# A change to a kernel

A Trainium2 kernel in raw Bass. Each change is traced through the code before it is run; then its result is given, and at the end why.

## The inputs

From the reference program:

~~~python
kernel_name = 'mk_adaln_attn_ffn_d1_seqx_r4_2db937'
~~~

The reference program's inputs, by name, type and shape:

~~~text
x: float32 [32, 64, 1024]
cond_128: float32 [32, 128]
fside_S_0: float32 [64]
L0_cond_W0: float32 [128, 128]
L0_cond_b0: float32 [128]
L0_cond_W1: float32 [128, 128]
L0_cond_b1: float32 [128]
L0_cond_W2: float32 [128, 8]
L0_cond_b2: float32 [8]
L0_cond_weight: float32 [8, 64, 64, 1]
L0_cond_bias_k: float32 [8, 64]
L0_attn_w_attn: float32 [3072, 1024]
L0_attn_w_proj: float32 [1024, 1024]
L0_attn_adapter_wte: float32 [10, 1024]
L0_attn_gating: float32 [1]
L0_cond2_weight: float32 [64, 16, 9]
L0_cond2_c_weight: float32 [64, 128]
L0_ffn_W_base: float32 [1024, 1024]
L0_ffn_b_base: float32 [1024]
L0_ffn_W_router: float32 [8, 1024]
L0_ffn_A: float32 [8, 16, 1024]
L0_ffn_B: float32 [8, 1024, 16]
~~~

## The kernel

This version passes the check below. Parts that the changes do not touch are left out, as marked.

~~~python
from contextlib import ExitStack
import numpy as np
import concourse.bass as bass
from concourse import mybir
F32 = mybir.dt.float32
F32R = mybir.dt.float32r
U32 = mybir.dt.uint32
ALU = mybir.AluOpType
ACT = mybir.ActivationFunctionType
AX = mybir.AxisListType.X
ds = bass.ds
P = 128
NB, NC, L = 32, 64, 1024
TOK = NB * NC
HD = 32
GH = P // HD
NG = L // P
UT = 512
NU = TOK // UT
UB = UT // NC
UP = UB // 2
KC = L // P
NP = NB // 2
NA = 10
NE, RANK = 8, 16
NM = 8
OB = NC * NM // P
TAPS, CG = 9, 16
PH = 8
CONV = NC // CG
NF = L + NE * RANK + NE
SCALE = 1.0 / float(np.sqrt(HD))
ASCALE = 1.0 / float(np.sqrt(L))
LORA_SCALE = 32 / RANK
HALF_SWAP = [(i + HD // 2) % HD for i in range(HD)]
Q_, K_, V_ = 0, 1, 2
MLP_COLS = (NB, P, 1, P, 1, NM, NC)
MIX_COLS = (OB * NC, OB, P // NM)
DMA_RING = 1024
def wait(eng, sem, value):
    if not isinstance(value, int) or value > 0:
        eng.wait_ge(sem, value)
def split_passes(hi_l, lo_l, hi_r, lo_r):
    return ((hi_l, hi_r), (hi_l, lo_r), (lo_l, hi_r))
class Space:
    def __init__(self, nc, prefix, at):
        self.nc, self.prefix, self.at = nc, prefix, at
    def take(self, name, shape, dt=F32):
        t = self.nc.alloc_sbuf_tensor_at(f"{self.prefix}_{name}", shape, dt, offset=self.at)
        self.at += -(-int(np.prod(shape[1:])) * 4 // 32) * 32
        return t
def split_columns(t, widths):
    ends = np.cumsum(widths)
    return [t[:, int(e - w):int(e)] for w, e in zip(widths, ends)]
def mixing(nc, ctx, d, psum, z, z_f, ctx_dram, first_weights, at):
    wst, whi, wlo, whi_f, w_in, w_hi, w_lo = first_weights
    NX = UP
    DC = 3
    bank = [psum[:, 512 * i:512 * (i + 1)] for i in range(8)]
    sb = Space(nc, "m", at).take
    def sem(name):
        return ctx.enter_context(nc.semaphore(name))
# ... lines 63 to 106 left out
    NCONST = 4
    zbank = [bank[6 - 2 * j:8 - 2 * j] for j in range(NX)]
    agg_psum, aggb_psum = bank[2:4], bank[0:2]
    def turns(eng, turn, between=None):
        turn(0)
        if between:
            between()
        for it in range(1, NP // NX):
            turn(it)
# ... lines 116 to 133 left out
    def tensor(pe):
        pe.wait_ge(mlp_in, 16)
        pe.matmul(bank[0][:, 0:NB], w0, condT, start=True, stop=True).then_inc(mlp_mm, 1)
        pe.matmul(bank[1][0:NB, 2 * NB:2 * NB + NC], condT, cwT, start=True, stop=True).then_inc(ctx_mm, 1)
        pe.wait_ge(mlp_act, 1)
        pe.matmul(bank[0][:, 64:64 + NB], w1, h0[:], start=True, stop=True).then_inc(mlp_mm, 1)
        pe.wait_ge(mlp_act, 2)
        pe.wait_ge(consts, 16 * NCONST)
        pe.wait_ge(ones_set, 1)
        pe.matmul(bank[0][0:NB, 128:128 + NM], h1[:], w2, start=True, stop=False)
        pe.matmul(bank[0][0:NB, 128:128 + NM], ones[0:1, 0:NB], b2[:], start=False, stop=True).then_inc(mlp_mm, 1)
        pe.wait_ge(soft, 5)
        pe.matmul(bank[1][:, 0:NB], att_wide[:].rearrange("b o k -> b (o k)"), ident[:], start=True, stop=True
                  ).then_inc(att_turned, 1)
        pe.wait_ge(att_spread, 1)
        for n in range(OB):
# ... lines 150 to 153 left out
            if n % 2:
                mm.then_inc(agg_mm, 1)
        pe.wait_ge(bias_wide, 1)
        for n in range(OB):
            wait(pe, aggb_copied[n % 2], n // 2)
            pe.matmul(aggb_psum[n % 2][:], biask_wide[:, n, :], att_sel[:].rearrange("p b o i -> p (b o i)"),
                      start=True, stop=True).then_inc(aggb_mm, 1)
        pe.wait_ge(agg_copied, 4)
        def turn(it):
            for j in range(NX):
# ... lines 164 to 168 left out
                for c in range(KC):
                    mm = pe.matmul(zbank[j][c // 4][:, (c % 4) * P:(c % 4 + 1) * P],
                                   xbuf[j][:, c * P:(c + 1) * P],
                                   aggT[:, ds(it * NX + j, 1), :, :].rearrange("p a b o -> p (a b o)"),
                                   start=True, stop=True)
                mm.then_inc(z_mm[j], 1)
        turns(pe, turn)
    def z_place(z, it, j, part, c0, c1):
        return z[:, ds(it, 1), part, c0:c1, j * P:(j + 1) * P].rearrange("p a c t -> p (a c) t")
    def agg_copy(copy, q, b):
        return copy(aggT[NC * b:NC * (b + 1), :, b, 32 * q:32 * q + 32].rearrange("p b o -> p o b"),
                    agg_psum[q][NC * b:NC * (b + 1), :].rearrange("p (o b) -> p o b", b=NP))
    def bias_copy(copy, n):
        o = P // NM
        return copy(aggb[:].rearrange("p (i b o) -> p b o i", b=2, o=NC)[:, :, n * o:(n + 1) * o, :],
                    aggb_psum[n % 2][:].rearrange("p (b o i) -> p b o i", b=2, i=NP))
    def scalar(act):
# ... lines 186 to 192 left out
        for b in range(2):
            agg_copy(lambda o, i: act.activation(o, i, ACT.Copy), 0, b).then_inc(agg_copied, 1)
        for n in range(1, OB, 2):
            act.wait_ge(aggb_mm, n + 1)
            bias_copy(lambda o, i: act.activation(o, i, ACT.Copy), n).then_inc(aggb_copied[1], 1)
        def split_weights():
            act.wait_ge(w_in, 16)
            for x in (K_, Q_, V_):
                act.activation(whi[:, :, x, :], wst[:, :, x, :], ACT.Copy).then_inc(w_hi[x], 1)
        def turn(it):
            for j in range(NX):
                act.wait_ge(z_sum[j], it + 1)
                act.activation(z_place(z, it, j, 0, 0, KC), zt[j][:], ACT.Copy).then_inc(z_hi[j], 1)
        turns(act, turn, split_weights)
    def z_lo(eng, it, j, c0, c1):
        return eng.tensor_tensor(z_place(z, it, j, 1, c0, c1), zt[j][:, c0:c1, :], z_place(z_f, it, j, 0, c0, c1),
                                 ALU.subtract)
    def gpsimd(pool):
        pool.memset(aggT[:], 0.0).then_inc(cleared, 1)
        def turn(it):
            for j in range(NX):
                pool.wait_ge(z_hi[j], it + 1)
                z_lo(pool, it, j, DC, KC).then_inc(z_lo_pool[j], 1)
        turns(pool, turn)
    def vector(dve):
# ... lines 218 to 221 left out
        dve.wait_ge(ctx_mm, 1)
        dve.tensor_tensor(ctx_bias[:], bank[1][0:NB, 2 * NB:2 * NB + NC], fside[:], ALU.add).then_inc(ctx_set, 1)
        dve.wait_ge(mlp_mm, 3)
        dve.reduce_max(stat[:, 0:1], bank[0][0:NB, 128:128 + NM], AX).then_inc(soft, 1)
# ... lines 226 to 249 left out
        def split_weights(names):
            for x in names:
                dve.wait_ge(w_hi[x], 1)
                dve.tensor_tensor(wlo[:, :, x, :], wst[:, :, x, :], whi_f[:, :, x, :], ALU.subtract
                                  ).then_inc(w_lo[x], 1)
        def make_lo(it, j):
            dve.wait_ge(z_hi[j], it + 1)
            z_lo(dve, it, j, 0, DC).then_inc(z_lo_dve[j], 1)
# ... lines 258 to 277 left out
def program(nc, d, psum, z, zbase, y_dram, x1_dram, ctx_dram, weights, out):
    wst, whi, wlo, whi_f, w_in, w_hi, w_lo = weights
    bank = [psum[:, 512 * i:512 * (i + 1)] for i in range(8)]
    with ExitStack() as ctx:
        def sem(name):
            return ctx.enter_context(nc.semaphore(name))
        Z = 2 * KC * UT * 4
# ... lines 285 to 306 left out
        both = Space(nc, "", adapters.at)
# ... lines 308 to 325 left out
        vbd = sb("vbd", [P, UP, 2, 2, 2 * HD])
        prob = [sb(f"prob{t}", [P, 8, NC]) for t in range(2)]
        pT = [sb(f"pT{t}", [P, UP, P]) for t in range(2)]
# ... lines 329 to 342 left out
        ysb = sb("ysb", [P, UT])
# ... lines 344 to 363 left out
        NST = 3
        wf_raw = [raw0[:], raw1[:], raw2[:]]
        PL = 5
        WF_DVE = (2, 5, 7)
        bS, bPT, bY, bAD, bQ, bK, bV = bank[0:2], bank[2], bank[3], bank[4], bank[5], bank[6], bank[7]
        AKT, AVS = 2 * P, 3 * P
        AR = GH * NA
        bF, bC, bP, bT = psum[:, 0:3 * 512], psum[:, 3 * 512:5 * 512], psum[:, 5 * 512:7 * 512], psum[:, 7 * 512:8 * 512]
        CW = 388
        cuts = [(512 * i, CW * i, min(CW * (i + 1), NF)) for i in range(3)]
        HID = 512 * 2 + L - 2 * CW
# ... lines 375 to 378 left out
        mm_done = {Q_: sem("a_q_mm"), K_: sem("a_k_mm"), V_: sem("a_v_mm")}
        turned = {Q_: sem("a_q_turned"), K_: sem("a_k_turned")}
        rotated = {Q_: sem("a_q_rotated"), K_: sem("a_k_rotated")}
        rot_step = sem("a_rot_step")
        kbd_set = sem("a_kbd_set")
# ... lines 384 to 401 left out
        ainv = sem("a_ainv")
        agated = sem("a_agated")
        aprobs = sem("a_aprobs")
        a_tr = sem("a_a_tr")
        aT_copied = sem("a_aT_copied")
        akv_mm = sem("a_akv_mm")
        akv_copied = sem("a_akv_copied")
        avs_set = sem("a_avs_set")
        avh_set = sem("a_avh_set")
        aweighted = sem("a_aweighted")
        aprob_hi = sem("a_aprob_hi")
        ak_tr = sem("a_ak_tr")
        akbd_set = sem("a_akbd_set")
        avbd_set = sem("a_avbd_set")
        y_mm = sem("a_y_mm")
        y_copied = sem("a_y_copied")
        y_out = sem("a_y_out")
        NCONST, NCLEAR, NFCONST = 10, 5, 3
        fconsts = sem("f_consts")
        edges = sem("f_edges")
        wp_in = sem("f_wp_in")
        wp_hi = sem("f_wp_hi")
        wp_lo_pool = sem("f_wp_lo_pool")
        wp_lo_dve = sem("f_wp_lo_dve")
        wf_in = [sem(f"f_wf_in{i}") for i in range(NST)]
        wf_hi_set = sem("f_wf_hi")
        wf_lo_pool = sem("f_wf_lo_pool")
        wf_lo_dve = sem("f_wf_lo_dve")
        ctxb_in = sem("f_ctxb_in")
        y_in = sem("f_y_in")
        y_hi = sem("f_y_hi")
# ... lines 433 to 460 left out
            nc, ctx, d, psum, z, z[:, :, :, :, :].bitcast(F32), ctx_dram, weights, adapters_at)
        mix_sync, mix_gpsimd, mix_tensor, mix_scalar, mix_vector = parts
        def wait_z(eng, units):
            eng.wait_ge(z_lo_pool[UP - 1], units)
            eng.wait_ge(z_lo_dve[UP - 1], units)
        block = ctx.enter_context(nc.Block())
        def first(g, u):
            return isinstance(g, int) and g == 0 and u == 0
        def last(g):
            return isinstance(g, int) and g == NG - 1
        def refill(g, u):
            return u == NU - 1 and not last(g)
        def wf_lo_count(i):
            made = [k for k in range(i + 1) if (k in WF_DVE) == (i in WF_DVE)]
            return (wf_lo_dve if i in WF_DVE else wf_lo_pool), len(made)
        @block.sync
        def _(sp):
            mix_sync(sp)
            wait_z(sp, NU)
            for dst, src in ((wte, "wteT"), (cosT, "cos"), (sinT, "sin"), (mask, "mask"), (ident, "ident"),
                             (gate, "gate"), (asel, "asel"), (amask, "amask"), (afold, "afold"), (alow, "alow")):
                sp.dma_start(dst[:], d[src]).then_inc(consts, 16)
            for dst, src in ((iota, "iota"), (loraB, "loraB"), (toep, "toep")):
                sp.dma_start(dst[:], d[src]).then_inc(fconsts, 16)
            def store_y(g, u):
                sp.wait_ge(y_copied, NU * g + u + 1)
                sp.dma_start(y_dram[u * UP:(u + 1) * UP, :, ds(g, 1), :].rearrange("i p a t -> p i (a t)"),
                             ysb[:].rearrange("p (i t) -> p i t", i=UP)).then_inc(y_out, 16)
            def load_wf(i):
                if i >= NST:
                    sp.wait_ge(*wf_lo_count(i - NST))
                sp.dma_start(wf_raw[i % NST], d["wffnT"][i]).then_inc(wf_in[i % NST], 16)
            def load_y(p):
                wait(sp, y_lo, p)
                sp.dma_start(yst[:], y_dram[ds(p, 1)].rearrange("a p k t -> p (a k) t")).then_inc(y_in, 16)
            def load_x(p):
                wait(sp, x1_set, p)
                sp.dma_start(xt[:], d["x"][ds(p * 2, 2)].rearrange("b c l -> (b c) l")).then_inc(x_in, 16)
            def early(u):
                if u == 1:
                    sp.wait_ge(mm_done[V_], NU * (NG - 1) + 1)
                    for c in range(KC):
                        sp.dma_start(wp_raw[:, c, :], d["wprojT"][c]).then_inc(wp_in, 16)
                if u == NU - 1:
                    sp.wait_ge(wp_lo_pool, PL)
                    sp.wait_ge(y_out, 16 * (NU * (NG - 1) + 1))
                    load_y(0)
                    load_x(0)
                    sp.wait_ge(wp_lo_dve, KC - PL)
                    load_wf(0)
            def unit_step(g, u):
                if last(g):
                    early(u)
                if not first(g, u):
                    store_y(*((g, u - 1) if u else (g - 1, NU - 1)))
                if u == 2 and not last(g):
                    for x in (Q_, K_, V_):
                        sp.wait_ge(w_lo[x], g + 1)
                    sp.dma_start(wst[:], d["wqkvT"][ds(g + 1, 1)].rearrange("a p k x c -> p (a k) x c")
                                 ).then_inc(w_in, 16)
            def put_aside(p):
                sp.wait_ge(x1_set, p + 1)
                sp.dma_start(x1_dram[ds(p, 1)].rearrange("a t l -> (a t) l"), x1[:]).then_inc(x1_out, 16)
            def spread(p):
                sp.wait_ge(x1_out, 16 * (p + 1))
                wait(sp, conv_mm, 2 * p)
                for f in range(PH):
                    q, u = (f - TAPS // 2) % PH, int(f < TAPS // 2)
                    sp.dma_start(x8[CG * f:CG * (f + 1), :, u:u + L // PH],
                                 x1_dram[ds(p, 1)].rearrange("a (g c) (q m) -> (a c) g q m", c=CG, q=PH)[:, :, q, :]
                                 ).then_inc(x8_in, 16)
            def store_out(p):
                sp.wait_ge(out_set, p + 1)
                sp.dma_start(out[ds(p * 2, 2)].rearrange("b c l -> (b c) l"), osb[:]).then_inc(stored, 16)
            for n in range(NG * NU):
                unit_step(n // NU, n % NU)
            sp.wait_ge(scores, 2 * NG * NU)
            sp.wait_ge(ascores, NG * NU)
            for i in range(1, NST + 1):
                load_wf(i)
# ... lines 541 to 550 left out
            load_x(1)
            sp.wait_ge(y_out, 16 * NG * NU)
            sp.dma_start(bbase[:], d["bbase"]).then_inc(bbase_in, 16)
            load_y(2)
            put_aside(1)
            spread(1)
            def pair_step(p, ahead):
                if ahead >= 2:
                    load_x(p + 2)
                if ahead >= 3:
                    load_y(p + 3)
                store_out(p)
                if ahead >= 2:
                    put_aside(p + 2)
                    spread(p + 2)
# ... lines 566 to 569 left out
        def _(pool):
            mix_gpsimd(pool)
            wait_z(pool, NU)
            for t in (kbd, vbd, akbd):
                pool.memset(t[:], 0.0).then_inc(cleared, 1)
            for t in (wte2, aprob):
                pool.memset(t[:].bitcast(F32), 0.0).then_inc(cleared, 1)
            pool.wait_ge(mm_done[V_], NU * NG - 1)
            for c in range(PL):
                pool.wait_ge(wp_hi, c + 1)
                pool.tensor_tensor(wplo[:, c, :], wp_raw[:, c, :], wphi[:, c, :].bitcast(F32), ALU.subtract
                                   ).then_inc(wp_lo_pool, 1)
            for i in range(KC):
                if i not in WF_DVE:
                    pool.wait_ge(wf_hi_set, i + 1)
                    pool.tensor_tensor(wflo[:, i, :], wf_raw[i % NST], wfhi[:, i, :].bitcast(F32), ALU.subtract
                                       ).then_inc(wf_lo_pool, 1)
            pool.wait_ge(fconsts, 16 * NFCONST)
            def add_bias(p):
                pool.wait_ge(x1_set, p + 1)
                wait(pool, out_set, p)
                pool.tensor_tensor(x1b[:].rearrange("p (m q) -> p q m", q=PH), x1[:].rearrange("p (q m) -> p q m", q=PH),
                                   bbase[:].rearrange("p (m q) -> p q m", q=PH), ALU.add).then_inc(x1b_set, 1)
            def pair_step(p, ahead):
                if ahead >= 1:
                    add_bias(p + 1)
            pool.wait_ge(wf_lo_pool, KC - len(WF_DVE))
            pool.wait_ge(bbase_in, 16)
            add_bias(0)
            for p in range(NP):
                pair_step(p, min(3, NP - 1 - p))
        @block.tensor
        def _(pe):
            mix_tensor(pe)
            def attend_scores(m, groups):
                pe.wait_ge(rotated[Q_], m + 1)
                pe.wait_ge(kbd_set, m + 1)
                wait(pe, aT_copied, m)
                wait(pe, pT_copied, 2 * m)
                wait(pe, ashifted, m)
                pe.wait_ge(akbd_set, groups)
                pe.wait_ge(avs_set, groups)
                for i in range(UP):
                    for b in range(2):
                        mm = pe.matmul(bAD[NC * b:NC * (b + 1), i * GH * NA:(i + 1) * GH * NA],
                                       qr[:, (2 * i + b) * NC:(2 * i + b + 1) * NC],
                                       akbd[:].rearrange("p h a -> p (h a)"), start=True, stop=True)
                mm.then_inc(ascores, 1)
                for s in range(UP):
                    for b in range(2):
                        for t in range(2):
                            heads = slice(2 * HD * t, 2 * HD * (t + 1))
                            mm = pe.matmul(bS[t][NC * b:NC * b + NC, s * 2 * NC:(s + 1) * 2 * NC],
                                           qr[heads, (2 * s + b) * NC:(2 * s + b + 1) * NC],
                                           kbd[heads, 2 * s + b, :, :].rearrange("p h k -> p (h k)"),
                                           start=True, stop=True)
                            if s == UP - 1 and b == 1:
                                mm.then_inc(scores, 1)
            def attend_transposes(m):
                pe.wait_ge(aprobs, m + 1)
                for i in range(UP):
                    tr = pe.transpose(bS[0][:, i * P:(i + 1) * P], aprob[:, i, :].bitcast(F32),
                                      ident[:])
                tr.then_inc(a_tr, 1)
                wait(pe, pT_copied, 2 * m)
                for t, dst in ((0, bPT), (1, bS[1])):
                    pe.wait_ge(probs, 2 * m + t + 1)
                    for j in range(4):
                        tr = pe.transpose(dst[:, j * P:(j + 1) * P],
                                          prob[t][:, 2 * j:2 * j + 2, :].rearrange("p h k -> p (h k)"), ident[:])
                    tr.then_inc(p_tr, 1)
            def attend_values(m, groups):
                pe.wait_ge(aT_copied, m + 1)
                pe.wait_ge(avbd_set, groups)
                wait(pe, y_copied, m)
                pe.matmul(bY[:], avbd[:], aT[:], start=True, stop=True)
                pe.wait_ge(vbd_set, m + 1)
                pe.wait_ge(pT_copied, 2 * m + 2)
                for s in range(UP):
                    for b in range(2):
                        for hp in range(2):
                            mm = pe.matmul(bY[2 * HD * hp:2 * HD * (hp + 1), (2 * s + b) * NC:(2 * s + b + 1) * NC],
                                           vbd[:, s, b, hp, :], pT[hp][:, s, NC * b:NC * b + NC],
                                           start=False, stop=True, skip_group_check=True)
                mm.then_inc(y_mm, 1)
            def turn_adapter(g):
                pe.wait_ge(akv_copied, g + 1)
                pe.matmul(bAD[:, AVS:AVS + P], asel[:], akv[:, P:2 * P], start=True, stop=True)
                pe.matmul(bAD[:, AKT:AKT + NA], akv[:, 0:P], afold[:], start=True, stop=True).then_inc(ak_tr, 1)
            def project_qkv(x, dst, g, u):
                pe.wait_ge(w_lo[x], g + 1)
                for c in range(KC):
                    if x == V_ and u == 0 and c == KC // 2:
                        turn_adapter(g)
                    for i, (w, zs) in enumerate(split_passes(whi, wlo, z[:, u, 0, c, :], z[:, u, 1, c, :])):
                        mm = pe.matmul(dst, w[:, c, x, :], zs,
                                       start=(c == 0 and i == 0), stop=(c == KC - 1 and i == 2))
                mm.then_inc(mm_done[x], 1)
            def turn_values(m):
                pe.wait_ge(vT_copied, m + 1)
                for i in range(UP):
                    tr = pe.transpose(bV[:, i * P:(i + 1) * P], vT[:, i * P:(i + 1) * P], ident[:])
                tr.then_inc(v_tr, 1)
            def project_adapter(g, n):
                pe.wait_ge(wte_lo, 1)
                pe.wait_ge(w_lo[V_], g + 1)
                wait(pe, ashifted, n)
                for c in range(KC):
                    for i, w in enumerate((whi, wlo)):
                        mm = pe.matmul(bAD[:, 0:2 * P], wte2[:, c * 2 * NA:c * 2 * NA + P],
                                       w[:, c, K_:V_ + 1, :].rearrange("p x c -> p (x c)"),
                                       start=(c == 0 and i == 0), stop=(c == KC - 1 and i == 1))
                mm.then_inc(akv_mm, 1)
            def unit_step(g, u):
                n = NU * g + u
                groups = g + 1 if u else g
                att = not first(g, u)
                if isinstance(g, int) and g == 0:
                    wait_z(pe, u + 1 if u == 0 else NU)
                if not att:
                    for j in range(2):
                        pe.wait_ge(z_sum[j], NP // UP)
                if att:
                    attend_scores(n - 1, groups)
                    turn_values(n - 1)
                wait(pe, turned[K_], n)
                project_qkv(K_, bK, g, u)
                wait(pe, turned[Q_], n)
                project_qkv(Q_, bQ, g, u)
                if u == 0:
                    project_adapter(g, n)
                if att:
                    attend_transposes(n - 1)
                wait(pe, vbd_set, n)
                project_qkv(V_, bV, g, u)
                if att:
                    attend_values(n - 1, groups)
            def project_out(p, c0, c1):
                if c0 == 0:
                    pe.wait_ge(y_lo, p + 1)
                    wait(pe, x1_set, p)
                for c in range(c0, c1):
                    for i, (y, w) in enumerate(split_passes(yhi, ylo, wphi, wplo)):
                        for n in range(2):
                            mm = pe.matmul(bP[:, n * 512:(n + 1) * 512], y[:, c, :], w[:, c, n * 512:(n + 1) * 512],
                                           start=(c == 0 and i == 0), stop=(c == KC - 1 and i == 2))
                if c1 == KC:
                    mm.then_inc(proj_mm, 1)
            def convolve(p):
                pe.wait_ge(x8_in, 16 * PH * (p + 1))
                wait(pe, conv_set, 2 * p)
                for b in range(2):
                    for g in range(CONV):
                        for j in range(2):
                            o = 512 * b + P * g
                            mm = pe.matmul(bC[:, o:o + P], x8[:, CONV * b + g, j:j + P], toep[:, g, j, :],
                                           start=(j == 0), stop=(j == 1))
                    mm.then_inc(conv_mm, 1)
            def last_layer(p, columns, c):
                if isinstance(p, int) and p == 0:
                    pe.wait_ge(*wf_lo_count(c))
                if c == 0:
                    pe.wait_ge(c_lo, 2 * (p + 1))
                for i, (a, w) in enumerate(split_passes(chi, clo, wfhi, wflo)):
                    for k in columns:
                        if c == 0 and i == 0:
                            wait(pe, bank_free[k], p)
                        at, n0, n1 = cuts[k]
                        mm = pe.matmul(bF[:, at:at + n1 - n0], a[:, c, :], w[:, c, n0:n1],
                                       start=(c == 0 and i == 0), stop=(c == KC - 1 and i == 2))
                        if c == KC - 1 and i == 2 and k == 2:
                            mm.then_inc(hidden_mm, 1)
                        if c == KC - 1 and i == 2 and k == 1:
                            mm.then_inc(ffn_mm, 1)
            def turn_hidden(p):
                pe.wait_ge(hw_set, p + 1)
                wait(pe, hwT_set, p)
                pe.transpose(bT[:, 0:P], hw[:], ident[:]).then_inc(hw_tr, 1)
            def low_rank(p):
                if isinstance(p, int) and p == 0:
                    pe.wait_ge(lora_lo, 1)
                pe.wait_ge(hwT_set, p + 1)
                for k in (2, 0, 1):
                    at, n0, n1 = cuts[k]
                    n1 = min(n1, L)
                    for h, w in split_passes(hwThi, hwTlo, loraBhi, loraBlo):
                        mm = pe.matmul(bF[:, at:at + n1 - n0], h[:], w[:, n0:n1],
                                       start=False, stop=True, skip_group_check=True)
                    if k != 0:
                        mm.then_inc(lora_mm, 1)
            for n in range(NG * NU):
                unit_step(n // NU, n % NU)
            m = NG * NU - 1
            attend_scores(m, NG)
            turn_values(m)
            pe.wait_ge(turned[Q_], NG * NU)
            pe.wait_ge(turned[K_], NG * NU)
            pe.wait_ge(wp_lo_pool, PL)
            pe.wait_ge(wp_lo_dve, KC - PL)
            project_out(0, 0, KC)
            attend_transposes(m)
            attend_values(m, NG)
            project_out(1, 0, 6)
            pe.wait_ge(fconsts, 16 * NFCONST)
            pe.wait_ge(y_copied, NG * NU)
            pe.wait_ge(ashifted, NG * NU)
            pe.wait_ge(edges, 2)
            convolve(0)
            project_out(1, 6, KC)
            def pair_step(p, ahead):
                if ahead >= 2:
                    for c in range(KC):
                        last_layer(p, (2, 0, 1), c)
# ... lines 783 to 787 left out
                    project_out(p + 2, 5, KC)
                    return
                for k in (2, 0, 1):
                    if k == 1:
# ... lines 792 to 800 left out
        def _(act):
            mix_scalar(act)
            act.wait_ge(consts, 16 * NCONST)
            act.wait_ge(cleared, NCLEAR)
            act.activation(wte2_parts[:, :, 0, :], wte[:], ACT.Copy).then_inc(wte_hi, 1)
            def split_hi(x, g, n):
                act.wait_ge(w_in, 16 * g + 16)
                wait(act, mm_done[x], n)
                if x != Q_:
                    wait(act, akv_mm, g)
                act.activation(whi[:, :, x, :], wst[:, :, x, :], ACT.Copy).then_inc(w_hi[x], 1)
            def attend_exp(m):
                for t in range(2):
                    act.wait_ge(shifted, 2 * m + t + 1)
                    act.activation(prob[t][:], prob[t][:], ACT.Exp, scale=SCALE).then_inc(exped, 1)
                act.wait_ge(ashifted, m + 1)
                act.activation(atmp[:], atmp[:], ACT.Exp, scale=ASCALE).then_inc(aexped, 1)
            def attend_copies(m):
                act.wait_ge(a_tr, m + 1)
                wait(act, y_mm, m)
                act.activation(aT[:], bS[0][:], ACT.Copy).then_inc(aT_copied, 1)
                for t, src in ((0, bPT), (1, bS[1])):
                    act.wait_ge(p_tr, 2 * m + t + 1)
                    act.activation(pT[t][:].rearrange("p s q -> p (s q)"), src[:], ACT.Copy).then_inc(pT_copied, 1)
            def y_copy(m):
                act.wait_ge(y_mm, m + 1)
                wait(act, y_out, 16 * m)
                act.activation(ysb[:], bY[:], ACT.Copy).then_inc(y_copied, 1)
            def wproj_hi(c0, c1):
                for c in range(c0, c1):
                    act.wait_ge(mm_done[V_], NU * (NG - 1) + 2)
                    act.wait_ge(wp_in, 16 * KC)
                    act.activation(wphi[:, c, :], wp_raw[:, c, :], ACT.Copy).then_inc(wp_hi, 1)
            def wffn_hi(i0, i1):
                for i in range(i0, i1):
                    act.wait_ge(mm_done[V_], NU * NG)
                    act.wait_ge(wf_in[i % NST], 16 * (i // NST + 1))
                    act.activation(wfhi[:, i, :], wf_raw[i % NST], ACT.Copy).then_inc(wf_hi_set, 1)
            def split_y(p):
                act.wait_ge(y_in, 16 * (p + 1))
                wait(act, proj_mm, p)
                act.activation(yhi[:], yst[:], ACT.Copy).then_inc(y_hi, 1)
            def split_conv(p):
                wait(act, ffn_mm, p)
                for b in range(2):
                    act.wait_ge(conv_set, 2 * p + b + 1)
                    act.activation(chi[:, :, NC * b:NC * (b + 1)], ct[:, :, NC * b:NC * (b + 1)], ACT.Copy
                                   ).then_inc(c_hi, 1)
            def route_and_copy(p):
                act.wait_ge(route, ROUTE_EXP + ROUTE_ALL * p)
                act.activation(rs[:, 1:2], rs[:, 0:1], ACT.Exp).then_inc(route_exp, 1)
                act.wait_ge(hw_tr, p + 1)
                wait(act, lora_mm, 2 * p)
                act.activation(hwThi[:], bT[:, 0:P], ACT.Copy).then_inc(hwT_hi, 1)
            def unit_step(g, u):
                n = NU * g + u
                att = not first(g, u)
                if att:
                    attend_exp(n - 1)
                act.wait_ge(rotated[K_], n + 1)
                wait(act, scores, 2 * n)
                for h in range(GH):
                    cp = act.activation(kbd[HD * h:HD * (h + 1), :, h % 2, :],
                                        kr[HD * h:HD * (h + 1), :].rearrange("p (b k) -> p b k", k=NC), ACT.Copy)
                cp.then_inc(kbd_set, 1)
                if refill(g, u):
                    split_hi(K_, g + 1, n + 1)
                if u == 0:
                    act.wait_ge(akv_mm, g + 1)
                    wait(act, ak_tr, g)
                    act.activation(akv[:], bAD[0:2 * NA, 0:2 * P], ACT.Copy).then_inc(akv_copied, 1)
                if att:
                    attend_copies(n - 1)
                if last(g) and u == 2:
                    wproj_hi(0, 4)
                if last(g) and u == NU - 1:
                    split_y(0)
                if refill(g, u):
                    split_hi(Q_, g + 1, n + 1)
                if u == 0:
                    act.wait_ge(ak_tr, g + 1)
                    wait(act, ascores, n)
                    for h in range(GH):
                        cp = act.activation(akbd[HD * h:HD * (h + 1), h, :], bAD[HD * h:HD * (h + 1), AKT:AKT + NA],
                                            ACT.Copy)
                    cp.then_inc(akbd_set, 1)
                act.wait_ge(mm_done[V_], n + 1)
                wait(act, v_tr, n)
                act.activation(vT[:], bV[:], ACT.Copy).then_inc(vT_copied, 1)
                if refill(g, u):
                    split_hi(V_, g + 1, n + 1)
                if att:
                    y_copy(n - 1)
                act.wait_ge(v_tr, n + 1)
                wait(act, y_mm, n)
                for b in range(2):
                    for h in range(2):
                        cp = act.activation(
                            vbd[NC * h:NC * (h + 1), :, b, :, HD * h:HD * (h + 1)],
                            bV[NC * b:NC * (b + 1), :].rearrange("p (s a h e) -> p s a h e", s=UP, a=2, h=2)[:, :, :, h, :],
                            ACT.Copy)
                cp.then_inc(vbd_set, 1)
                if last(g) and u == 2:
                    wproj_hi(4, KC)
            for n in range(NG * NU):
                unit_step(n // NU, n % NU)
            wffn_hi(0, 1)
            m = NG * NU - 1
            attend_exp(m)
            wffn_hi(1, 4)
# ... lines 911 to 913 left out
            wffn_hi(4, KC - 1)
            act.wait_ge(y_out, 16 * NG * NU)
            act.wait_ge(fconsts, 16 * NFCONST)
            act.activation(loraBhi[:], loraB[:], ACT.Copy).then_inc(lora_hi, 1)
            wffn_hi(KC - 1, KC)
            split_conv(0)
            def pair_step(p, ahead):
                if ahead >= 2:
                    split_y(p + 2)
                route_and_copy(p)
                if ahead >= 1:
                    split_conv(p + 1)
# ... lines 926 to 928 left out
        def _(dve):
# ... lines 930 to 936 left out
            def split_lo(x, g, n):
                dve.wait_ge(w_hi[x], g + 1)
                wait(dve, mm_done[x], n)
                if x != Q_:
                    wait(dve, akv_mm, g)
                dve.tensor_tensor(wlo[:, :, x, :], wst[:, :, x, :], whi_f[:, :, x, :], ALU.subtract
                                  ).then_inc(w_lo[x], 1)
            def rotate(x, src, dst, n, used, count):
                tab = [t[:].rearrange("p (a k) -> p a k", a=1).broadcast_to([P, UB, NC]) for t in (cosT, sinT)]
                i = 0 if x == K_ else 2
                dve.wait_ge(mm_done[x], n + 1)
                wait(dve, rotated[Q_ if x == K_ else K_], n if x == K_ else n + 1)
                for s, c in used:
                    wait(dve, s, c)
                dve.tensor_tensor(dst[:].rearrange("p (b k) -> p b k", k=NC),
                                  src[:].rearrange("p (b k) -> p b k", k=NC), tab[0], ALU.mult).then_inc(rot_step, 1)
                dve.stream_shuffle(rot[:], src[:], HALF_SWAP).then_inc(turned[x], 1)
                dve.wait_ge(turned[x], n + 1)
                r = rot[:].rearrange("p (b k) -> p b k", k=NC)
                dve.tensor_tensor(r, r, tab[1], ALU.mult).then_inc(rot_step, 1)
                dve.wait_ge(rot_step, 4 * n + i + 2)
                dve.tensor_tensor(dst[:], dst[:], rot[:], ALU.add).then_inc(rotated[x], 1)
            def attend_softmax(m):
                maskb = mask[:].rearrange("p (a k) -> p a k", a=1).broadcast_to([P, 8, NC])
                def spread(t, k):
                    return stat[:, t, k, :].rearrange("p (a b) -> p a b", b=1).broadcast_to([P, 8, NC])
                def aspread(k):
                    return astat[:, k, :].rearrange("p (a b) -> p a b", b=1).broadcast_to([P, UP * GH, NA])
                for t in range(2):
                    dve.wait_ge(scores, 2 * m + t + 1)
                    wait(dve, p_tr, 2 * m)
                    dve.tensor_tensor(prob[t][:], bS[t][:].rearrange("p (a k) -> p a k", k=NC), maskb, ALU.add
                                      ).then_inc(masked, 1)
                    dve.wait_ge(masked, 2 * m + t + 1)
                    dve.tensor_reduce(stat[:, t, 0, :], prob[t][:], AX, ALU.max).then_inc(row_max, 1)
                    dve.wait_ge(row_max, 2 * m + t + 1)
                    dve.tensor_tensor(prob[t][:], prob[t][:], spread(t, 0), ALU.subtract).then_inc(shifted, 1)
                dve.wait_ge(ascores, m + 1)
                asrc = bAD[:, 0:UP * GH * NA].rearrange("p (a k) -> p a k", k=NA)
                dve.tensor_reduce(astat[:, 0, :], asrc, AX, ALU.max).then_inc(amax, 1)
                dve.wait_ge(amax, m + 1)
                wait(dve, aprobs, m)
                dve.tensor_tensor(atmp[:], asrc, aspread(0), ALU.subtract).then_inc(ashifted, 1)
                for t in range(2):
                    dve.wait_ge(exped, 2 * m + t + 1)
                    dve.tensor_reduce(stat[:, t, 1, :], prob[t][:], AX, ALU.add).then_inc(row_sum, 1)
                    dve.wait_ge(row_sum, 2 * m + t + 1)
                    dve.reciprocal(stat[:, t, 2, :], stat[:, t, 1, :]).then_inc(inverted, 1)
                    dve.wait_ge(inverted, 2 * m + t + 1)
                    dve.tensor_tensor(prob[t][:], prob[t][:], spread(t, 2), ALU.mult).then_inc(probs, 1)
                dve.wait_ge(aexped, m + 1)
                dve.tensor_reduce(astat[:, 1, :], atmp[:], AX, ALU.add).then_inc(asum, 1)
                dve.wait_ge(asum, m + 1)
                dve.reciprocal(astat[:, 2, :], astat[:, 1, :]).then_inc(ainv, 1)
                dve.wait_ge(ainv, m + 1)
                dve.tensor_scalar(astat[:, 2, :], astat[:, 2, :], gate[:, 0:1], None, ALU.mult).then_inc(agated, 1)
                dve.wait_ge(agated, m + 1)
                wait(dve, a_tr, m)
                dve.tensor_tensor(atmp[:], atmp[:], aspread(2), ALU.mult).then_inc(aweighted, 1)
                dve.wait_ge(aweighted, m + 1)
                parts = aprob[:, :, 0:3 * AR].rearrange("p i (c k) -> p i c k", c=3)
                flat = atmp[:].rearrange("p (i h) a -> p i (h a)", i=UP)
                dve.tensor_copy(parts[:, :, 0:3:2, :],
                                flat.rearrange("p i (c k) -> p i c k", c=1).broadcast_to([P, UP, 2, AR])
                                ).then_inc(aprob_hi, 1)
                dve.wait_ge(aprob_hi, m + 1)
                dve.tensor_tensor(aprob[:, :, AR:2 * AR], flat, aprob[:, :, 0:AR].bitcast(F32), ALU.subtract
                                  ).then_inc(aprobs, 1)
            def wproj_lo(c0, c1):
                for c in range(c0, c1):
                    dve.wait_ge(mm_done[V_], NU * NG - 1)
                    dve.wait_ge(wp_hi, c + 1)
                    dve.tensor_tensor(wplo[:, c, :], wp_raw[:, c, :], wphi[:, c, :].bitcast(F32), ALU.subtract
                                      ).then_inc(wp_lo_dve, 1)
            def wffn_lo(i):
                dve.wait_ge(wf_hi_set, i + 1)
                dve.tensor_tensor(wflo[:, i, :], wf_raw[i % NST], wfhi[:, i, :].bitcast(F32), ALU.subtract
                                  ).then_inc(wf_lo_dve, 1)
            def split_y(p):
                dve.wait_ge(y_hi, p + 1)
                wait(dve, proj_mm, p)
                dve.tensor_tensor(ylo[:], yst[:], yhi[:].bitcast(F32), ALU.subtract).then_inc(y_lo, 1)
            def residual(p):
                dve.wait_ge(proj_mm, p + 1)
                dve.wait_ge(x_in, 16 * (p + 1))
                wait(dve, x1b_set, p)
                wait(dve, x1_out, 16 * p)
                dve.tensor_tensor(x1[:].rearrange("p (q m) -> p m q", q=PH), bP.rearrange("p (m q) -> p m q", q=PH),
                                  xt[:].rearrange("p (m q) -> p m q", q=PH), ALU.add).then_inc(x1_set, 1)
            def convolved(p):
                wait(dve, c_lo, 2 * p)
                wait(dve, ffn_mm, p)
                for b in range(2):
                    tokens = slice(NC * b, NC * (b + 1))
                    dve.wait_ge(conv_mm, 2 * p + b + 1)
                    dve.tensor_tensor(
                        ct[:, :, tokens].rearrange("p q (g o) -> p g q o", g=CONV),
                        bC[:, 512 * b:512 * (b + 1)].rearrange("p (g q o) -> p g q o", g=CONV, q=PH),
                        ctxb[:, ds(p * P + b * NC, NC)].rearrange("p (g a o) -> p g a o", g=CONV, a=1)
                        .broadcast_to([P, CONV, PH, CG]), ALU.add).then_inc(conv_set, 1)
                    dve.wait_ge(c_hi, 2 * p + b + 1)
                    dve.tensor_tensor(clo[:, :, tokens], ct[:, :, tokens], chi[:, :, tokens].bitcast(F32), ALU.subtract
                                      ).then_inc(c_lo, 1)
            def router(p):
                base = ROUTE_ALL * p
                count = [0]
                def then(ins):
                    ins.then_inc(route, 1)
                    count[0] += 1
                    dve.wait_ge(route, base + count[0])
# ... lines 1047 to 1055 left out
                dve.wait_ge(route_exp, p + 1)
                then(dve.tensor_scalar(rs[:, 2:3], rs[:, 1:2], 1.0, None, ALU.add))
                then(dve.reciprocal(rs[:, 3:4], rs[:, 2:3]))
                then(dve.tensor_scalar(rs[:, 6:7], rs[:, 3:4], LORA_SCALE, None, ALU.mult))
                then(dve.tensor_tensor(rs[:, 7:8], rs[:, 1:2], rs[:, 6:7], ALU.mult))
                for k in range(2):
                    then(dve.tensor_scalar(we[:, k, :], iota[:], rs[:, 4 + k:5 + k], rs[:, 6 + k:7 + k],
                                           ALU.is_equal, ALU.mult))
                then(dve.tensor_tensor(we[:, 2, :], we[:, 0, :], we[:, 1, :], ALU.add))
                assert count[0] == ROUTE_ALL
                wait(dve, hw_tr, p)
# ... lines 1067 to 1069 left out
                                  ALU.mult).then_inc(hw_set, 1)
                dve.wait_ge(hwT_hi, p + 1)
                wait(dve, lora_mm, 2 * p)
                dve.tensor_tensor(hwTlo[:], bT[:, 0:P], hwThi[:].bitcast(F32), ALU.subtract).then_inc(hwT_set, 1)
            def finish(p):
                dve.wait_ge(lora_mm, 2 * p + 1)
                dve.wait_ge(x1b_set, p + 1)
                wait(dve, stored, 16 * p)
                dve.tensor_tensor(osb[:, 2 * CW:L], bF[:, 1024:HID], x1b[:, 2 * CW:L], ALU.add).then_inc(hidden_free, 1)
                dve.wait_ge(lora_mm, 2 * p + 2)
                dve.tensor_tensor(osb[:, 0:2 * CW].rearrange("p (a c) -> p a c", a=2),
                                  bF[:, 0:1024].rearrange("p (a c) -> p a c", a=2)[:, :, 0:CW],
                                  x1b[:, 0:2 * CW].rearrange("p (a c) -> p a c", a=2), ALU.add).then_inc(out_set, 1)
            def unit_step(g, u):
                n = NU * g + u
                if not first(g, u):
                    attend_softmax(n - 1)
                rotate(K_, bK, kr, n, ((kbd_set, n),), n)
                if last(g) and u == NU - 1:
                    wproj_lo(PL, KC - 1)
                rotate(Q_, bQ, qr, n, ((scores, 2 * n), (ascores, n)), n)
                if refill(g, u):
                    split_lo(K_, g + 1, n + 1)
                    split_lo(Q_, g + 1, n + 1)
                    split_lo(V_, g + 1, n + 1)
                if u == 0:
                    dve.wait_ge(akbd_set, g + 1)
                    wait(dve, avbd_set, g)
                    dve.tensor_tensor(avs[:], bAD[:, AVS:AVS + P], amask[:], ALU.mult).then_inc(avs_set, 1)
                    dve.wait_ge(avs_set, g + 1)
                    dve.tensor_scalar(avh[:], avs[:], alow[:, 0:1], None, ALU.mult).then_inc(avh_set, 1)
                    dve.wait_ge(avh_set, g + 1)
                    wait(dve, y_mm, n)
                    dve.tensor_tensor(avbd[:], avs[:], avh[:].bitcast(F32), ALU.subtract).then_inc(avbd_set, 1)
                if last(g) and u == NU - 1:
                    wproj_lo(KC - 1, KC)
                    split_y(0)
            for n in range(NG * NU):
                unit_step(n // NU, n % NU)
            attend_softmax(NG * NU - 1)
            wffn_lo(WF_DVE[0])
            residual(0)
            split_y(1)
            wffn_lo(WF_DVE[1])
            dve.wait_ge(fconsts, 16 * NFCONST)
            dve.wait_ge(ctxb_in, 16)
            dve.wait_ge(wp_lo_dve, KC - PL)
            convolved(0)
            wffn_lo(WF_DVE[2])
            residual(1)
            dve.wait_ge(y_out, 16 * NG * NU)
            dve.wait_ge(lora_hi, 1)
            dve.tensor_tensor(loraBlo[:], loraB[:], loraBhi[:].bitcast(F32), ALU.subtract).then_inc(lora_lo, 1)
            def pair_step(p, ahead):
                if ahead >= 2:
                    split_y(p + 2)
                router(p)
                if ahead >= 2:
                    finish(p)
                if ahead >= 1:
                    convolved(p + 1)
                if ahead < 2:
                    finish(p)
                if ahead >= 2:
                    residual(p + 2)
            for p in range(NP):
                pair_step(p, min(3, NP - 1 - p))
ROUTE_EXP, ROUTE_ALL = 3, 12
def build(nc, d, out):
    y_dram = nc.dram_tensor("y_scratch", (NP, P, NG, P), F32).ap()
    ctx_dram = nc.dram_tensor("ctx_scratch", (1, TOK), F32).ap()
    x1_dram = nc.dram_tensor("x1_scratch", (NP, P, L), F32).ap()
    with ExitStack() as ctx:
        psum = ctx.enter_context(nc.psum_tensor("psum", [P, 8 * 512], F32))
        zbase = -(-nc.sbuf_base // 32) * 32
        z = ctx.enter_context(nc.sbuf_tensor("z", [P, NU, 2, KC, UT], F32R))
        wst = ctx.enter_context(nc.sbuf_tensor("w_st", [P, KC, 3, P], F32))
        whi = ctx.enter_context(nc.sbuf_tensor("w_hi", [P, KC, 3, P], F32R))
        wlo = ctx.enter_context(nc.sbuf_tensor("w_lo", [P, KC, 3, P], F32R))
        w_in = ctx.enter_context(nc.semaphore("w_in"))
        w_his = {x: ctx.enter_context(nc.semaphore(f"w_hi_set{x}")) for x in (Q_, K_, V_)}
        w_los = {x: ctx.enter_context(nc.semaphore(f"w_lo_set{x}")) for x in (Q_, K_, V_)}
        weights = (wst, whi, wlo, whi[:, :, :, :].bitcast(F32), w_in, w_his, w_los)
        program(nc, d, psum, z, zbase, y_dram, x1_dram, ctx_dram, weights, out)
def constants():
# ... lines 1155 to 1160 left out
    return {
        "asel": ((row[None, :] % NA == np.arange(2 * NA)[:, None] % NA) & (part < 3)[None, :]).astype(np.float32),
        "afold": np.tile(np.eye(NA, dtype=np.float32), (2, 1)),
        "alow": (part == 2)[:, None].astype(np.float32),
        "amask": ((row[:, None] // NA == np.arange(P)[None, :] // HD) & (part < 3)[:, None]).astype(np.float32),
        "cos": np.tile(np.concatenate([cos, cos], 0), (GH, 1)),
        "sin": np.tile(np.concatenate([-sin, sin], 0), (GH, 1)),
        "mask": np.where(k <= q, 0.0, -1e30).astype(np.float32),
        "ident": np.eye(P, dtype=np.float32),
        "iota": np.tile(np.arange(NE, dtype=np.float32), (P, 1)),
# ... lines 1171 to 1201 left out
def kernel(**inputs):
# ... lines 1203 to 1206 left out
    for name, a in {**layouts({k: np.asarray(a) for k, a in inputs.items()}), **constants()}.items():
        a = np.ascontiguousarray(a)
        arrays[f"in_{name}"] = a
        d[name] = nc.dram_tensor(f"in_{name}", a.shape, mybir.dt.from_np(a.dtype), kind="ExternalInput").ap()
    out = nc.dram_tensor("out_0", (NB, NC, L), F32, kind="ExternalOutput").ap()
# ... lines 1212 to 1215 left out
~~~

## The check

Each version is built for the chip and then run in the instruction-level simulator with its race detector on. The run must end, and the outputs must be finite and agree with the reference within bounds. A version can fail by a data race, a semaphore race, a deadlock, NaN or inf, wrong values, a read of memory that it has not written, or a refusal by the build. The simulator fills memory that was never written with NaN and refuses most reads of bytes that still belong to an earlier tile. The race detector takes semaphore waits and drains, with what follows from them, as order. Queue order serves between TensorE's matmuls and transposes, except in the row-tile case below; on another engine it does not order a compute instruction's write after an earlier compute instruction's read, whatever the distance. It also counts as data races, when nothing orders them, two engines on one PSUM bank and 32-partition quadrant, reads included; two matmuls from different row tiles of one tiling mode into one bank and quadrant; and two Pool instructions in which different Q7 cores both read or both write the same 16 partitions, the cores being counted from each operand's start partition. A wait on an engine's compute instruction covers its earlier compute instructions. Most reads of SBUF or PSUM bytes last written under another tensor's name are refused, padding included.

## Change 1, to the kernel above

~~~diff
--- before.py
+++ after.py
@@ -414,6 +414,7 @@
         akbd_set = sem("a_akbd_set")
         avbd_set = sem("a_avbd_set")
         y_mm = sem("a_y_mm")
+        y_even = sem("a_y_even")
         y_copied = sem("a_y_copied")
         y_out = sem("a_y_out")
         NCONST, NCLEAR, NFCONST = 10, 5, 3
@@ -473,6 +474,8 @@
         def wf_lo_count(i):
             made = [k for k in range(i + 1) if (k in WF_DVE) == (i in WF_DVE)]
             return (wf_lo_dve if i in WF_DVE else wf_lo_pool), len(made)
+        def odd_heads(m):
+            return bK if m < NG * NU - 1 else bV
         @block.sync
         def _(sp):
             mix_sync(sp)
@@ -645,13 +648,18 @@
                 pe.matmul(bY[:], avbd[:], aT[:], start=True, stop=True)
                 pe.wait_ge(vbd_set, m + 1)
                 pe.wait_ge(pT_copied, 2 * m + 2)
+                if m < NG * NU - 1:
+                    pe.wait_ge(turned[K_], m + 2)
                 for s in range(UP):
                     for b in range(2):
                         for hp in range(2):
-                            mm = pe.matmul(bY[2 * HD * hp:2 * HD * (hp + 1), (2 * s + b) * NC:(2 * s + b + 1) * NC],
-                                           vbd[:, s, b, hp, :], pT[hp][:, s, NC * b:NC * b + NC],
-                                           start=False, stop=True, skip_group_check=True)
-                mm.then_inc(y_mm, 1)
+                            for h, dst in enumerate((bY, odd_heads(m))):
+                                rows = slice(NC * h, NC * (h + 1))
+                                mm = pe.matmul(dst[2 * HD * hp:2 * HD * (hp + 1), (2 * s + b) * NC:(2 * s + b + 1) * NC],
+                                               vbd[rows, s, b, hp, :], pT[hp][rows, s, NC * b:NC * b + NC],
+                                               start=(h == 1), stop=True, skip_group_check=True)
+                                if s == UP - 1 and b == 1 and hp == 1:
+                                    mm.then_inc(y_mm, 1)
             def turn_adapter(g):
                 pe.wait_ge(akv_copied, g + 1)
                 pe.matmul(bAD[:, AVS:AVS + P], asel[:], akv[:, P:2 * P], start=True, stop=True)
@@ -693,6 +701,7 @@
                     attend_scores(n - 1, groups)
                     turn_values(n - 1)
                 wait(pe, turned[K_], n)
+                wait(pe, y_copied, n - 1)
                 project_qkv(K_, bK, g, u)
                 wait(pe, turned[Q_], n)
                 project_qkv(Q_, bQ, g, u)
@@ -764,6 +773,7 @@
             turn_values(m)
             pe.wait_ge(turned[Q_], NG * NU)
             pe.wait_ge(turned[K_], NG * NU)
+            pe.wait_ge(y_copied, NG * NU - 1)
             pe.wait_ge(wp_lo_pool, PL)
             pe.wait_ge(wp_lo_dve, KC - PL)
             project_out(0, 0, KC)
@@ -817,15 +827,15 @@
                 act.activation(atmp[:], atmp[:], ACT.Exp, scale=ASCALE).then_inc(aexped, 1)
             def attend_copies(m):
                 act.wait_ge(a_tr, m + 1)
-                wait(act, y_mm, m)
+                wait(act, y_mm, 2 * m)
                 act.activation(aT[:], bS[0][:], ACT.Copy).then_inc(aT_copied, 1)
                 for t, src in ((0, bPT), (1, bS[1])):
                     act.wait_ge(p_tr, 2 * m + t + 1)
                     act.activation(pT[t][:].rearrange("p s q -> p (s q)"), src[:], ACT.Copy).then_inc(pT_copied, 1)
             def y_copy(m):
-                act.wait_ge(y_mm, m + 1)
+                act.wait_ge(y_mm, 2 * m + 2)
                 wait(act, y_out, 16 * m)
-                act.activation(ysb[:], bY[:], ACT.Copy).then_inc(y_copied, 1)
+                act.activation(ysb[:], bY[:], ACT.Copy).then_inc(y_even, 1)
             def wproj_hi(c0, c1):
                 for c in range(c0, c1):
                     act.wait_ge(mm_done[V_], NU * (NG - 1) + 2)
@@ -892,7 +902,7 @@
                 if att:
                     y_copy(n - 1)
                 act.wait_ge(v_tr, n + 1)
-                wait(act, y_mm, n)
+                wait(act, y_mm, 2 * n)
                 for b in range(2):
                     for h in range(2):
                         cp = act.activation(
@@ -1002,6 +1012,9 @@
                 dve.wait_ge(aprob_hi, m + 1)
                 dve.tensor_tensor(aprob[:, :, AR:2 * AR], flat, aprob[:, :, 0:AR].bitcast(F32), ALU.subtract
                                   ).then_inc(aprobs, 1)
+            def add_odd_heads(m):
+                dve.wait_ge(y_even, m + 1)
+                dve.tensor_tensor(ysb[:], odd_heads(m)[:], ysb[:], ALU.add).then_inc(y_copied, 1)
             def wproj_lo(c0, c1):
                 for c in range(c0, c1):
                     dve.wait_ge(mm_done[V_], NU * NG - 1)
@@ -1082,6 +1095,8 @@
                                   x1b[:, 0:2 * CW].rearrange("p (a c) -> p a c", a=2), ALU.add).then_inc(out_set, 1)
             def unit_step(g, u):
                 n = NU * g + u
+                if n >= 2:
+                    add_odd_heads(n - 2)
                 if not first(g, u):
                     attend_softmax(n - 1)
                 rotate(K_, bK, kr, n, ((kbd_set, n),), n)
@@ -1099,16 +1114,18 @@
                     dve.wait_ge(avs_set, g + 1)
                     dve.tensor_scalar(avh[:], avs[:], alow[:, 0:1], None, ALU.mult).then_inc(avh_set, 1)
                     dve.wait_ge(avh_set, g + 1)
-                    wait(dve, y_mm, n)
+                    wait(dve, y_mm, 2 * n)
                     dve.tensor_tensor(avbd[:], avs[:], avh[:].bitcast(F32), ALU.subtract).then_inc(avbd_set, 1)
                 if last(g) and u == NU - 1:
                     wproj_lo(KC - 1, KC)
                     split_y(0)
             for n in range(NG * NU):
                 unit_step(n // NU, n % NU)
+            add_odd_heads(NG * NU - 2)
             attend_softmax(NG * NU - 1)
             wffn_lo(WF_DVE[0])
             residual(0)
+            add_odd_heads(NG * NU - 1)
             split_y(1)
             wffn_lo(WF_DVE[1])
             dve.wait_ge(fconsts, 16 * NFCONST)
~~~

### Trace

1. The hunks, in order.
- A semaphore `y_even` is added.
- `odd_heads(m)` returns `bK` (bank 6) for m < 31 and `bV` (bank 7) for m = 31. Here NU = 4, NG = 8 and NG*NU = 32.
- `attend_values` gains `turned[K_] >= m + 2`. Each K=128 matmul becomes two K=64 ones: rows 0–63 into `bY`, rows 64–127 into `odd_heads(m)` with start=True. `y_mm` now gets two increments per m.
- PE gains `y_copied` waits before the K projection (n-1) and before `project_out(0)` (31).
- Every printed `y_mm` wait is rescaled.
- `y_copy` increments `y_even`. DVE's new `add_odd_heads` adds the odd bank into `ysb` and increments `y_copied`.
- `add_odd_heads` is placed at the start of DVE unit n (for n-2), after the loop (30), and after `residual(0)` (31).

2. Arithmetic of the split. `vbd[NC*h:NC*(h+1), :, b, :, HD*h:HD*(h+1)]` is the only block written per h. The other 32 columns of each row half stay zero from `pool.memset`. So h=0 gives even-head values and zeros for the odd head, and h=1 gives the reverse. `pT` rows are (h k), from the transpose of `prob[t][:, 2*j:2*j+2, :]`, so `pT[hp][rows, ...]` is the matching half. The sum of the two banks equals the old product.

3. PSUM flags. `bY` takes `avbd` with start=True over the whole bank, then h=0 adds with start=False where the bits are set. The h=1 matmuls each use start=True into `bK`. By the Trainium skill's PSUM page that clears bits of the bank in the written quadrants, not data. Does it lose anything? The sixteen outputs are 4 s × 2 b column blocks of 64 by two partition halves, disjoint and never accumulated. They cover all 512 columns and 128 partitions, so `odd_heads(m)[:]` is wholly written before it is read.

4. Row tiles. Do two row tiles of one mode meet in a bank? h=0 (row tile 0) always goes to `bY`; h=1 (row tile 64) always goes to bank 6 or 7. The separate banks close this. The `avbd` matmul before them is 128 rows, a different mode, and issues earlier on the same queue. Start partitions 0 and 64 on both inputs and outputs are legal tile positions.

5. Completion. The last h=0 and last h=1 matmul (s=3, b=1, hp=1) each increment `y_mm`, so each row tile has its own signal. Waits are at 2m, 2m+2 and 2n only, so none can be met by one of a pair. The rewrites of `aT`/`pT` (2*m), `vbd` (2*n) and `avbd` (2*n) therefore wait for both row tiles.

6. Bank 6 in and out. Unit n projects K(n) into `bK`; DVE reads it in the multiply and in the shuffle that increments `turned[K_]` to n+1. `attend_values(n-1)` waits `turned[K_] >= n+1`, which covers both reads. Next, K(n+1) waits `y_copied >= n`, which is `add_odd_heads(n-1)` done.
- n=1: wait value 0 skips, and no odd data exists yet.
- n=2: waits 1, reached after odd(0) is read.
- n=31: waits 30, covering odd(29).
- Tail: `project_out(0)` writes `bP`, banks 5 and 6, after `y_copied >= 31`, covering odd(30).

7. Bank 7 for m=31. `turn_values(31)` writes `bV`; ACT reads it into `vbd`, and PE waits `vbd_set >= 32` before the odd matmuls. The next printed user is `turn_hidden`, which waits `hw_set`, incremented by DVE in `router(0)`. A wait on that covers DVE's earlier `add_odd_heads(31)`.

8. `ysb`. ACT writes after `y_out >= 16*m`; DVE waits `y_even >= m+1`, reads and writes in place with the same pattern; SP waits `y_copied >= m+1`. Can ACT overwrite before the DMA ends? `y_out` at 16*m needs stores 0..m-1 complete, and store m is issued only after `y_copied` m+1, which follows that wait. So at most one store is in flight, and partial counts cannot mix. DVE has one PSUM and one SBUF input, which is legal.

9. `bY` reuse. `attend_values(m)` waits `y_copied >= m`, which now comes from DVE after `y_even`, so ACT's read is done. `convolve(0)` writes banks 3 and 4 after `y_copied >= 32`; the same chain closes it.

10. Deadlock in the steady loop. DVE at the start of unit n waits `y_even >= n-1`, from ACT `y_copy(n-2)` in ACT unit n-1. That needs `y_mm` from PE `attend_values(n-2)` in unit n-1, which needs `turned[K_] >= n`, from DVE unit n-1, already behind. PE's new wait before K(n) points at the start of DVE unit n. None of these edges goes forward.
- Middle refill trip, g=3: SP at n=14 runs `store_y` for 13, needing `y_copied` 14 from DVE unit 15's start, which needs only ACT unit 14. SP then loads `wst`, and ACT `split_hi` in unit 15 gets it. DVE reaches unit 15's start without that load.

11. Deadlock near the end. SP unit 31 waits `y_out >= 16*29`: stores 0..28. Store 29 was issued at unit 30 after DVE unit 31's start. `load_y(0)` leads to ACT `split_y(0)` and then DVE `split_y(0)`, closing DVE unit 31. SP's wait on `wp_lo_dve` is met by `wproj_lo(KC - 1, KC)`, before that point. Then `add_odd_heads(30)` uses ACT `y_copy(30)`, whose `y_out >= 480` is store 29. `store_y` for 30 follows. PE passes `y_copied >= 31` and runs `project_out(0)`.

12. Final add. DVE runs `attend_softmax(31)`, `wffn_lo(2)`, `residual(0)`, then waits `y_even >= 32`. `wffn_lo(2)` needs `wf_hi_set` 3, with its loads issued in SP's loop up to `load_wf(3)`. `residual(0)` needs `proj_mm` 1 and the `x_in` loaded earlier. `attend_values(31)` needs `y_copied` 31 and ACT's copies, and nothing after DVE's final add. ACT's three tail lines and SP's ten are not printed; the visible chain does not need `y_copied` 32 before ACT's `y_copy(31)`. PE's `project_out(1, 0, 6)` needs `split_y(1)` after the add, and is behind `attend_values(31)` anyway.

13. Weighing. No space grows; one semaphore is added. The riskiest new access is the row-tile-64 write into `bK` while it alternates with K projections. It is closed on entry by `pe.wait_ge(turned[K_], m + 2)` and on exit by `wait(pe, y_copied, n - 1)`. What remains is the unprinted tail and the 128-row to 64-row switch inside `bY`, which are different tiling modes. The forecast is a pass.

Verdict before the run: it passes the check (chance of passing: 84 in 100).

### Result

The version passed the check. It also gave the right result on a Trainium2 chip.

## Why change 1 passed

A near version failed with a data race:

~~~text
PsumBankConflict: PSUM bank conflict (core 0): PE WRITE(psum) and the earlier DVE READ(psum) both use PSUM bank 6, partitions 0-31, and nothing orders them: the earlier instruction is DVE instruction #1023 and engine PE is only synchronized with DVE instructions through #1022.
Prior Instruction I-12817 : DVE TensorTensor wait:S[a_y_even]>=31 out=[dt.float32@a_ysb_99_set:[[512, 128], [1, 512]]] in=[dt.float32@psum_set+3072:[[4096, 128], [1, 512]], dt.float32@a_ysb_99_set:[[512, 128], [1, 512]]] op=AluOpType.add  update:S[a_y_copied]++1
[cut]
~~~

From that version to this one:

~~~diff
--- before.py
+++ after.py
@@ -774,4 +774,5 @@
             pe.wait_ge(turned[Q_], NG * NU)
             pe.wait_ge(turned[K_], NG * NU)
+            pe.wait_ge(y_copied, NG * NU - 1)
             pe.wait_ge(wp_lo_pool, PL)
             pe.wait_ge(wp_lo_dve, KC - PL)
~~~

Splitting each values matmul into two 64-row halves puts two row tiles to work, and the Trainium skill's PSUM page says different row tiles may not access one bank at the same time. The odd halves therefore go to another bank, `bK` (bank 6) for all m but the last, and that bank gains a late DVE reader: `add_odd_heads`.

The easiest place to break is the next PE write to bank 6. Inside the loop it is the K projection, held by `wait(pe, y_copied, n - 1)`. After the loop no K projection follows. The next writer is `project_out(0, 0, KC)` into `bP`, banks 5 and 6, while DVE may still be reading the odd heads of m = 30. `pe.wait_ge(y_copied, NG * NU - 1)` waits for 31, the increment of exactly that add.

The near version lacks only this line. Its message names the DVE add waiting `a_y_even`>=31, reading `psum_set+3072` (bank 6), and a PE write that nothing orders after it; PE is synchronized one DVE instruction short. The PE instruction is cut from the message, so `project_out(0)` is the likely one. The deciding rule, two engines on one bank and quadrant without order, is in the check, the message and the PSUM page.

The trace in hindsight. The forecast was right. Step 6 decided it: its tail line, "after `y_copied >= 31`, covering odd(30)", is the wait the near version lacks. Step 4 closes the other risk, the row tiles.

Step 10 is false in "which needs only ACT unit 14". `store_y` for 13 needs `add_odd_heads(13)` at DVE unit 15's start, which needs `y_copy(13)` in ACT unit 14; but DVE must also finish unit 14, including `attend_softmax(13)`, so the quoted "only" is too narrow. No cycle follows.

Step 7's ordering through `hw_set` passes over partly unprinted `router` lines, and step 12 leaves tail lines unseen. The pass settles both doubts for the simulator; the chip run gave the right result.

To carry over. When a PSUM bank is lent to a second use with a reader on another engine, find every later writer of that bank, including the first one after the loop under another name such as `bP`, and check that each waits for that reader.
